# A change to a kernel

A Trainium2 kernel in Tile for eight cores. Each change is traced through the code before it is run; then its result is given, and at the end why.

## The inputs

From the reference program:

~~~python
kernel_name = 'mk_xattn_ffn_d1_seqx_r4_9a0e3e'
~~~

The reference program's inputs, by name, type and shape, before any split over the cores:

~~~text
x: bfloat16 [1, 2048, 256]
ctx_512: bfloat16 [1, 1601, 128]
L0_xattn_Wq: bfloat16 [256, 256]
L0_xattn_Wkv: bfloat16 [512, 128]
L0_xattn_Wo: bfloat16 [256, 256]
L0_ffn_kernel_router_DE: bfloat16 [256, 8]
L0_ffn_kernel_gating_EDF: bfloat16 [8, 256, 512]
L0_ffn_kernel_up_EDF: bfloat16 [8, 256, 512]
L0_ffn_kernel_down_EFD: bfloat16 [8, 512, 256]
~~~

## The kernel

This version passes the check below.

~~~python
import contextlib
import numpy as np
import concourse.bass as bass
from concourse import mybir
from concourse.masks import make_identity
from concourse.kernels.custom_comms.mesh import tile_mesh_allgather_device
F32 = mybir.dt.float32
BF = mybir.dt.bfloat16
ACT = mybir.ActivationFunctionType
ALU = mybir.AluOpType
T = 256
QB = 64
NB = T // QB
S = 1601
NJ = 12
E = 8
FF = 512
def input_shard_spec():
    return {"x": (None, ("core_a", "core_b", "hbm"), None)}
def _consts():
    c = np.zeros((128, 436), np.float32)
    p = np.arange(128)
    c[:, 0] = (p // 16) % 2 == 0
    c[:, 1] = (p // 16) % 2 == 1
    for h in range(8):
        c[:, 2 + h] = p // 16 == h
        c[:, 18 + 8 + h] = p // 16 == h
    for h in range(16):
        c[h, 34 + h % 2] = 1.0
        a = 164 + (h // 2) * 34 + (h % 2) * 17
        c[h, a:a + 17] = 1.0
    c[:, 36:164] = np.eye(128)
    return c
def kernel(tc, ins, outs):
    nc = tc.nc
    x_d = ins["x"][0]
    z_d = ins["ctx_512"][0]
    wq_d, wkv_d, wo_d = ins["L0_xattn_Wq"], ins["L0_xattn_Wkv"], ins["L0_xattn_Wo"]
    wr_d = ins["L0_ffn_kernel_router_DE"]
    wg_d, wu_d, wd_d = (ins["L0_ffn_kernel_gating_EDF"], ins["L0_ffn_kernel_up_EDF"],
                        ins["L0_ffn_kernel_down_EFD"])
    out_d = outs[0][0]
    const_d = nc.inline_tensor(_consts(), name="kconsts")
    with contextlib.ExitStack() as st:
        cp = st.enter_context(tc.sbuf_pool(name="cp", bufs=1))
        wk = st.enter_context(tc.sbuf_pool(name="wk", bufs=2))
        ptp = st.enter_context(tc.sbuf_pool(name="ptp", bufs=8))
        ps_s = st.enter_context(tc.psum_pool(name="ps_s", bufs=2))
        ps_o = st.enter_context(tc.psum_pool(name="ps_o", bufs=1))
        ps_g = st.enter_context(tc.psum_pool(name="ps_g", bufs=2))
        ps_m = st.enter_context(tc.psum_pool(name="ps_m", bufs=1))
        ET = mybir.EngineType
        st.enter_context(tc.manual_schedule(engines={ET.PE, ET.Activation, ET.DVE}))
        cst = cp.tile([128, 436], F32, name="cst")
        x_sb = cp.tile([128, 2, 256], BF, name="x_sb")
        z_sb = cp.tile([128, 13, 128], BF, name="z_sb")
        z64 = cp.tile([128, 128], BF, name="z64")
        wkv_sb = cp.tile([128, 4, 128], BF, name="wkv_sb")
        wq_sb = cp.tile([128, 2, 256], BF, name="wq_sb")
        wo_sb = cp.tile([128, 2, 256], BF, name="wo_sb")
        xr = x_d.rearrange("(t p) d -> p t d", p=128)
        wkvr = wkv_d.rearrange("(o p) l -> p o l", p=128)
        nc.sync.dma_start(out=x_sb[:, 0], in_=xr[:, 0])
        nc.scalar.dma_start(out=wkv_sb[:, 0], in_=wkvr[:, 0])
        nc.sync.dma_start(out=z_sb[:, 0:4, :], in_=z_d[0:512, :].rearrange("(p j) l -> p j l", p=128))
        nc.scalar.dma_start(out=wq_sb[:], in_=wq_d.rearrange("(o p) i -> p o i", p=128))
        nc.sync.dma_start(out=cst[:, 0:36], in_=const_d[:, 0:36])
        nc.sync.dma_start(out=z_sb[:, 4:12, :], in_=z_d[512:1536, :].rearrange("(p j) l -> p j l", p=128))
        nc.sync.dma_start(out=wkv_sb[:, 1:4], in_=wkvr[:, 1:4])
        nc.sync.dma_start(out=x_sb[:, 1], in_=xr[:, 1])
        nc.sync.dma_start(out=z64[0:64, :], in_=z_d[1536:1600, :])
        nc.sync.dma_start(out=z64[64:128, :], in_=z_d[1536:1600, :])
        nc.sync.dma_start(out=z_sb[0:1, 12, :], in_=z_d[1600:1601, :])
        nc.sync.dma_start(out=cst[:, 36:436], in_=const_d[:, 36:436])
        nc.sync.dma_start(out=wo_sb[:], in_=wo_d.rearrange("(o p) i -> p o i", p=128))
        x_res = cp.tile([64, NB, 256], BF, name="x_res")
        nc.sync.dma_start(out=x_res[:], in_=x_d.rearrange("(b p) d -> p b d", p=64))
        wr_b = cp.tile([128, 2, 8], BF, name="wr_b")
        nc.sync.dma_start(out=wr_b[:], in_=wr_d.rearrange("(k p) e -> p k e", p=128))
        wg = cp.tile([128, E, 2, FF], BF, name="wg")
        wu = cp.tile([128, E, 2, FF], BF, name="wu")
        wd = cp.tile([128, E, 4, 256], BF, name="wd")
        for e in range(E):
            nc.sync.dma_start(out=wg[:, e], in_=wg_d[e].rearrange("(k p) f -> p k f", p=128))
            nc.sync.dma_start(out=wu[:, e], in_=wu_d[e].rearrange("(k p) f -> p k f", p=128))
            nc.sync.dma_start(out=wd[:, e], in_=wd_d[e].rearrange("(f p) d -> p f d", p=128))
        zz = cp.tile([128, 512], BF, name="zz")
        nc.vector.memset(zz[:], 0.0)
        def warm(n, w=512):
            dum = ps_g.tile([128, 512], F32, name="dum", tag="g")
            for _ in range(n):
                nc.tensor.matmul(dum[:, 0:w], zz[:, 0:128], zz[:, 0:w])
        warm(5)
        tb = cp.tile([1, 1], F32, name="tb")
        nc.scalar.activation(tb[:], zz[0:1, 0:1], ACT.Exp)
        identb = cp.tile([128, 128], BF, name="identb")
        make_identity(nc, identb[:])
        ident = cst[:, 36:164]
        nhalf = cp.tile([128, 2], F32, name="nhalf")
        nc.gpsimd.memset(nhalf[:], -0.5)
        onesb = cp.tile([64, 128], BF, name="onesb")
        nc.gpsimd.memset(onesb[:], 1.0)
        V = cp.tile([128, NJ, 16, 17], BF, name="V")
        VL = cp.tile([128, 4, 2, 34], BF, name="VL")
        v1r = cp.tile([1, 16, 17], BF, name="v1r")
        def rstd_of(mv, n, w, out):
            ve = wk.tile([128, 2], F32, name="ve")
            nc.vector.tensor_scalar(ve[0:n, 0:w], mv, 1e-5, None, ALU.add)
            nc.gpsimd.tensor_tensor(out, ve[0:n, 0:w], nhalf[0:n, 0:w], ALU.pow)
        vcopy = nc.vector.tensor_copy
        acopy = nc.scalar.copy
        xn = cp.tile([128, 2, 256], BF, name="xn")
        ln = []
        for t in range(2):
            st1 = cp.tile([128, 6], F32, name=f"st1{t}")
            mv1 = cp.tile([128, 2], F32, name=f"mv1{t}")
            rs1 = cp.tile([128, 1], F32, name=f"rs1{t}")
            ln.append((st1, mv1, rs1))
        def ln_a(t):
            st1, mv1, rs1 = ln[t]
            nc.vector.bn_stats(st1[:], x_sb[:, t, :])
            nc.vector.bn_aggr(mv1[:], st1[:])
            rstd_of(mv1[:, 1:2], 128, 1, rs1[:])
        def ln_b(t):
            st1, mv1, rs1 = ln[t]
            nc.vector.tensor_scalar(xn[:, t, :], x_sb[:, t, :], mv1[:, 0:1], rs1[:], ALU.subtract, ALU.mult)
        wkvT = cp.tile([128, 512], BF, name="wkvT")
        wqT = cp.tile([128, 2, 256], BF, name="wqT")
        zT = cp.tile([128, 13 * 128], BF, name="zT")
        zT1 = cp.tile([128, 1], BF, name="zT1")
        KT = [cp.tile([128, 13 * 128], BF, name=f"KT{u}") for u in range(2)]
        K1 = [cp.tile([128, 1], F32, name=f"K1{u}") for u in range(2)]
        xnT = cp.tile([128, 2, 256], BF, name="xnT")
        Qp = [cp.tile([128, 2, T], BF, name=f"Qp{u}") for u in range(2)]
        Qz = [cp.tile([128, 4, 2, 128], BF, name=f"Qz{u}") for u in range(2)]
        for u in range(2):
            nc.gpsimd.memset(Qz[u][:], 0.0)
        def ztrans(c, eng):
            pz = ps_g.tile([128, 512], BF, name="pz", tag="g")
            for i in range(4):
                nc.tensor.transpose(pz[:, i * 128:(i + 1) * 128], z_sb[:, 4 * c + i, :], identb[:])
            eng(zT[:, c * 512:(c + 1) * 512], pz[:])
        def kproj(u, c, eng):
            pk = ps_g.tile([128, 512], F32, name="pk", tag="g")
            nc.tensor.matmul(pk[:], wkvT[:, u * 128:(u + 1) * 128], zT[:, c * 512:(c + 1) * 512])
            eng(KT[u][:, c * 512:(c + 1) * 512], pk[:])
        def vproj(j0, eng):
            pv = ps_g.tile([128, 2, 256], F32, name="pv", tag="g")
            for i in range(2):
                nc.tensor.matmul(pv[:, i, :], zT[:, (j0 + i) * 128:(j0 + i + 1) * 128], wkvT[:, 256:512])
            eng(V[:, j0:j0 + 2, :, 0:16], pv[:].rearrange("p i (h d) -> p i h d", d=16))
        def xtrans(t):
            px = ps_g.tile([128, 2, 128], BF, name="px", tag="g")
            for k in range(2):
                nc.tensor.transpose(px[:, k, :], xn[:, t, k * 128:(k + 1) * 128], identb[:])
            vcopy(xnT[:, :, t * 128:(t + 1) * 128], px[:])
        def qproj(u, t, split):
            ts = slice(t * 128, (t + 1) * 128)
            pqq = ps_g.tile([128, 128], F32, name="pqq", tag="g")
            for k in range(2):
                nc.tensor.matmul(pqq[:], wqT[:, k, u * 128:(u + 1) * 128], xnT[:, k, ts],
                                 start=(k == 0), stop=(k == 1))
            nc.vector.tensor_scalar(Qp[u][:, 0, ts], pqq[:], cst[:, 0:1], None, ALU.mult)
            if split:
                nc.scalar.mul(Qp[u][:, 1, ts], pqq[:], cst[:, 1:2])
            else:
                nc.vector.tensor_scalar(Qp[u][:, 1, ts], pqq[:], cst[:, 1:2], None, ALU.mult)
            if t == 0:
                for g in range(4):
                    rs = slice(32 * g, 32 * g + 32)
                    nc.gpsimd.tensor_copy(Qz[u][rs, g], Qp[u][rs, :, 0:128])
        ln_a(0)
        pw = ps_g.tile([128, 128], BF, name="pw", tag="g")
        nc.tensor.transpose(pw[:], wkv_sb[:, 0, :], identb[:])
        acopy(wkvT[:, 0:128], pw[:])
        warm(1)
        pz = ps_g.tile([128, 512], BF, name="pz0", tag="g")
        for i in range(4):
            nc.tensor.transpose(pz[:, i * 128:(i + 1) * 128], z_sb[:, i, :], identb[:])
        acopy(zT[:, 0:256], pz[:, 0:256])
        ln_b(0)
        vcopy(zT[:, 256:512], pz[:, 256:512])
        pq = ps_g.tile([128, 2, 256], BF, name="pq", tag="g")
        for k in range(2):
            for o in range(2):
                nc.tensor.transpose(pq[:, k, o * 128:(o + 1) * 128], wq_sb[:, o, k * 128:(k + 1) * 128], identb[:])
        vcopy(wqT[:], pq[:])
        xtrans(0)
        pk = ps_g.tile([128, 512], F32, name="pk0", tag="g")
        for i in range(2):
            nc.tensor.matmul(pk[:, 256 * i:256 * i + 256], wkvT[:, 0:128], zT[:, 256 * i:256 * i + 256])
        acopy(KT[0][:, 0:512], pk[:])
        qproj(0, 0, False)
        nc.gpsimd.memset(V[:, :, :, 16:17], 1.0)
        nc.gpsimd.memset(VL[:], 0.0)
        nc.gpsimd.memset(VL[0:64, :, 0, :].rearrange("p g (a c) -> p g a c", a=2)[:, :, :, 16:17], 1.0)
        nc.gpsimd.memset(VL[64:128, :, 1, :].rearrange("p g (a c) -> p g a c", a=2)[:, :, :, 16:17], 1.0)
        nc.gpsimd.memset(v1r[:], 1.0)
        wr = cp.tile([128, 2, 8], F32, name="wr")
        nc.gpsimd.tensor_copy(wr[:], wr_b[:])
        woT = cp.tile([128, 2, 256], BF, name="woT")
        wops = []
        for o in range(2):
            for par in range(2):
                wop = cp.tile([128, 8, 16], BF, name=f"wop{o}{par}")
                nc.gpsimd.tensor_copy(wop[:], wo_sb[:, o, :].rearrange("p (r a d) -> p r a d", a=2, d=16)[:, :, par, :])
                wops.append(wop)
        V1 = cp.tile([16, 272], BF, name="V1")
        P1 = cp.tile([16, NB, 2, QB], BF, name="P1")
        kbs = [cp.tile([128, 16], BF, name=f"kb{u}") for u in range(2)]
        def wkv_rest():
            pw = ps_g.tile([128, 384], BF, name="pwr", tag="g")
            for o in range(3):
                nc.tensor.transpose(pw[:, o * 128:(o + 1) * 128], wkv_sb[:, o + 1, :], identb[:])
            vcopy(wkvT[:, 128:512], pw[:])
        def left_t():
            pz = ps_g.tile([128, 256], BF, name="pz3", tag="g")
            nc.tensor.transpose(pz[:, 0:128], z64[:], identb[:])
            nc.tensor.transpose(pz[:, 128:129], z_sb[0:1, 12, :], identb[0:1, 0:1])
            vcopy(zT[:, 1536:1664], pz[:, 0:128])
            vcopy(zT1[:], pz[:, 128:129])
        def left_k():
            for u in range(2):
                pk = ps_g.tile([128, 65], F32, name="pk3", tag="g")
                nc.tensor.matmul(pk[:, 0:64], wkvT[:, u * 128:(u + 1) * 128], zT[:, 1536:1600])
                nc.tensor.matmul(pk[:, 64:65], wkvT[:, u * 128:(u + 1) * 128], zT1[:])
                vcopy(KT[u][:, 1536:1600], pk[:, 0:64])
                vcopy(K1[u][:], pk[:, 64:65])
                nc.vector.tensor_scalar(kbs[u][:], cst[:, 2 + 16 * u:18 + 16 * u], K1[u][:], None, ALU.mult)
        def left_v():
            pv = ps_g.tile([128, 256], F32, name="pv3", tag="g")
            nc.tensor.matmul(pv[:], zT[:, 1536:1664], wkvT[:, 256:512])
            for u in range(2):
                sl = slice(64 * u, 64 * u + 64)
                for a in range(2):
                    vcopy(VL[sl, :, u, 17 * a:17 * a + 16],
                          pv[sl, 128 * u:128 * u + 128].rearrange("p (g a d) -> p g a d", a=2, d=16)[:, :, a, :])
        def left_v1():
            pv1 = ps_g.tile([1, 256], F32, name="pv1", tag="g")
            nc.tensor.matmul(pv1[:], zT1[:], wkvT[:, 256:512])
            vcopy(v1r[:, :, 0:16], pv1[:].rearrange("p (h d) -> p h d", d=16))
        def left_v1b():
            pv1b = ps_g.tile([16, 272], F32, name="pv1b", tag="g")
            nc.tensor.matmul(pv1b[:], onesb[0:1, 0:16], v1r[:].rearrange("p h d -> p (h d)"))
            nc.vector.tensor_tensor(V1[:], pv1b[:], cst[0:16, 164:436], ALU.mult)
        def wo_t(o):
            pw2 = ps_g.tile([128, 2, 128], BF, name="pw2", tag="g")
            for par in range(2):
                nc.tensor.transpose(pw2[:, par, :], wops[2 * o + par][:].rearrange("p r d -> p (r d)"), identb[:])
            vcopy(woT[:, :, o * 128:(o + 1) * 128], pw2[:])
        p1 = cp.tile([16, T], F32, name="p1")
        def key1_s():
            ps1 = ps_g.tile([16, 256], F32, name="ps1", tag="g")
            n = 0
            for u in range(2):
                for par in range(2):
                    nc.tensor.matmul(ps1[:], kbs[u][:], Qp[u][:, par, :], start=(n == 0), stop=(n == 3))
                    n += 1
            nc.scalar.activation(p1[:], ps1[:], ACT.Exp, scale=0.25)
            for par in range(2):
                nc.vector.tensor_scalar(P1[:, :, par, :], p1[:].rearrange("p (b q) -> p b q", b=NB),
                                        cst[0:16, 34 + par:35 + par], None, ALU.mult)
        def prologue_rest():
            for f in (lambda: ztrans(1, vcopy), wkv_rest, lambda: kproj(0, 1, vcopy), lambda: ztrans(2, vcopy),
                      lambda: kproj(0, 2, vcopy), lambda: vproj(0, vcopy), lambda: vproj(2, vcopy),
                      lambda: qproj(1, 0, False), lambda: kproj(1, 0, vcopy), lambda: vproj(4, vcopy),
                      lambda: vproj(6, vcopy), lambda: kproj(1, 1, vcopy), lambda: vproj(8, vcopy),
                      lambda: vproj(10, vcopy), left_t, lambda: kproj(1, 2, vcopy), lambda: ln_a(1),
                      left_k, lambda: ln_b(1), left_v, left_v1, lambda: xtrans(1), left_v1b,
                      lambda: qproj(0, 1, False), lambda: qproj(1, 1, False), lambda: wo_t(0), lambda: wo_t(1),
                      key1_s):
                f()
                yield
        def chain(b, o_ps, ctx):
            r = wk.tile([128, 8], F32, name="r")
            on = wk.tile([128, 8, 16], F32, name="on")
            for a in range(2):
                sl = slice(64 * a, 64 * a + 64)
                nc.vector.reciprocal(r[sl, :], o_ps[sl, :, 17 * a + 16])
                nc.vector.tensor_tensor(on[sl, :, :], o_ps[sl, :, 17 * a:17 * a + 16],
                                        r[sl, :].unsqueeze(2).to_broadcast([64, 8, 16]), ALU.mult)
            for _ in range(2):
                yield
            pt = ps_m.tile([128, 128], F32, name="pt", tag="m")
            nc.tensor.transpose(pt[:], on[:].rearrange("p r d -> p (r d)"), ident)
            oT = wk.tile([128, 2, 128], BF, name="oT")
            vcopy(oT[:, 0, :], pt[:])
            nc.vector.tensor_tensor(oT[:, 1, :], pt[:], oT[:, 0, :], ALU.subtract)
            for _ in range(2):
                yield
            pw3 = ps_m.tile([64, 256], F32, name="pw3", tag="m")
            n = 0
            for hl in range(2):
                for a in range(2):
                    nc.tensor.matmul(pw3[:], oT[:, hl, 64 * a:64 * a + 64], woT[:, a, :], start=(n == 0), stop=(n == 3))
                    n += 1
            x1 = wk.tile([64, 256], F32, name="x1")
            nc.vector.tensor_tensor(x1[:], pw3[:], x_res[:, b, :], ALU.add)
            st2 = wk.tile([64, 6], F32, name="st2")
            mv2 = wk.tile([64, 2], F32, name="mv2")
            rs2 = wk.tile([64, 1], F32, name="rs2")
            nc.vector.bn_stats(st2[:], x1[:])
            nc.vector.bn_aggr(mv2[:], st2[:])
            rstd_of(mv2[:, 1:2], 64, 1, rs2[:])
            xn2 = wk.tile([64, 256], F32, name="xn2")
            nc.vector.tensor_scalar(xn2[:], x1[:], mv2[:, 0:1], rs2[:], ALU.subtract, ALU.mult)
            for _ in range(4):
                yield
            px2 = ps_m.tile([128, 2, 64], F32, name="px2", tag="m")
            for k in range(2):
                nc.tensor.transpose(px2[:, k, :], xn2[:, k * 128:(k + 1) * 128], cst[0:64, 36:100])
            xT = wk.tile([128, 2, 64], F32, name="xT")
            xTb = wk.tile([128, 2, 64], BF, name="xTb")
            vcopy(xT[:], px2[:])
            vcopy(xTb[:], px2[:])
            for _ in range(2):
                yield
            pr = ps_m.tile([64, 8], F32, name="pr", tag="m")
            for k in range(2):
                nc.tensor.matmul(pr[:], xT[:, k, :], wr[:, k, :], start=(k == 0), stop=(k == 1))
            lg = wk.tile([64, 8], F32, name="lg")
            vcopy(lg[:], pr[:])
            m8 = wk.tile([64, 8], F32, name="m8")
            nc.vector.max(m8[:], lg[:])
            nm = wk.tile([64, 1], F32, name="nm")
            nc.vector.tensor_scalar(nm[:], m8[:, 0:1], -1.0, None, ALU.mult)
            for _ in range(2):
                yield
            pe = wk.tile([64, 8], F32, name="pe")
            sm = wk.tile([64, 1], F32, name="sm")
            nc.scalar.activation(pe[:], lg[:], ACT.Exp, bias=nm[:], accum_out=sm[:])
            rr = wk.tile([64, 1], F32, name="rr")
            nc.vector.reciprocal(rr[:], sm[:])
            for _ in range(2):
                yield
            ep = wk.tile([64, 8], F32, name="ep")
            nc.scalar.activation(ep[:], pe[:], ACT.Exp, scale=rr[:])
            me = wk.tile([64, 8], F32, name="me")
            s2 = wk.tile([64, 1], F32, name="s2")
            nc.vector.scalar_tensor_tensor(me[:], lg[:], m8[:, 1:2], ep[:], ALU.is_ge, ALU.mult, accum_out=s2[:])
            r2 = wk.tile([64, 1], F32, name="r2")
            nc.vector.reciprocal(r2[:], s2[:])
            w = wk.tile([64, 8], BF, name="w")
            nc.vector.tensor_scalar(w[:], me[:], r2[:], 0.5, ALU.mult, ALU.mult)
            wdg = wk.tile([64, 8, 64], BF, name="wdg")
            nc.vector.tensor_tensor(wdg[:], identb[0:64, 0:64].unsqueeze(1).to_broadcast([64, 8, 64]),
                                    w[:].unsqueeze(2).to_broadcast([64, 8, 64]), ALU.mult)
            for _ in range(4):
                yield
            pwb = ps_m.tile([128, 8, 64], F32, name="pwb", tag="m")
            nc.tensor.matmul(pwb[:].rearrange("p e t -> p (e t)"), onesb[:], wdg[:].rearrange("p e t -> p (e t)"))
            xw = wk.tile([128, 2, 8, 64], BF, name="xw")
            for k in range(2):
                nc.vector.tensor_tensor(xw[:, k], pwb[:], xTb[:, k, :].unsqueeze(1).to_broadcast([128, 8, 64]), ALU.mult)
            ctx.update(x1=x1, xTb=xTb, xw=xw)
            for _ in range(2):
                yield
        every = cp.tile([64, NB, 8, 256], BF, name="every")
        def experts(b, ctx):
            x1, xTb, xw = ctx["x1"], ctx["xTb"], ctx["xw"]
            fresh = b + 2 not in d_tiles
            if fresh:
                pd = ps_o.tile([128, 400], F32, name="od", tag="o")[:, 272:400].rearrange("p (r c) -> p r c", c=64)
            else:
                pd = d_tiles[b + 2]
            tail = b >= NB - 2
            if tail:
                done = []
            hs = {}
            pgs = {}
            def gate(e):
                pgs[e] = ps_g.tile([128, 2, 4, 64], F32, name="pg", tag="g")
                for f in range(4):
                    for k in range(2):
                        nc.tensor.matmul(pgs[e][:, 0, f, :], wg[:, e, k, f * 128:(f + 1) * 128], xTb[:, k, :],
                                         start=(k == 0), stop=(k == 1))
            def up(e):
                for f in range(4):
                    for k in range(2):
                        nc.tensor.matmul(pgs[e][:, 1, f, :], wu[:, e, k, f * 128:(f + 1) * 128], xw[:, k, e, :],
                                         start=(k == 0), stop=(k == 1))
            def tanh(e):
                th = wk.tile([128, 4, 64], F32, name="th", bufs=3)
                nc.scalar.activation(th[:], pgs[e][:, 0], ACT.Tanh, scale=0.5)
                return th
            def prod(e, th):
                pg = pgs.pop(e)
                a = wk.tile([128, 4, 64], F32, name="a")
                nc.vector.scalar_tensor_tensor(a[:], th[:], 1.0, pg[:, 0], ALU.add, ALU.mult)
                h = wk.tile([128, 4, 64], BF, name="h", bufs=4)
                nc.vector.tensor_tensor(h[:], a[:], pg[:, 1], ALU.mult)
                hs[e] = h
            def down(e):
                h = hs.pop(e)
                for dd in range(2):
                    for f in range(4):
                        nc.tensor.matmul(pd[:, dd, :], wd[:, e, f, dd * 128:(dd + 1) * 128], h[:, f, :],
                                         start=(fresh and e == 0 and f == 0 and dd == 0), stop=(e == E - 1 and f == 3),
                                         skip_group_check=True)
            th = None
            for e in range(E):
                gate(e)
                yield
                if th is not None:
                    prod(e - 1, th)
                up(e)
                th = tanh(e)
                yield
                if e >= 2:
                    down(e - 2)
                yield
            prod(E - 1, th)
            down(E - 2)
            yield
            down(E - 1)
            ds = wk.tile([128, 2, 64], F32, name="ds")
            vcopy(ds[:], pd)
            yield
            yield
            pf = ps_m.tile([64, 256], F32, name="pf", tag="m")
            for dd in range(2):
                nc.tensor.transpose(pf[:, dd * 128:(dd + 1) * 128], ds[:, dd, :], ident)
            Y = wk.tile([64, 256], BF, name="Y")
            nc.vector.tensor_tensor(Y[:], pf[:], x1[:], ALU.add)
            tile_mesh_allgather_device(tc, every[:, b], Y[:], "R p f -> S p R f",
                                       replica_groups=[list(range(8))])
            nc.sync.dma_start(out=out_d.rearrange("(r b p) d -> b p r d", r=8, p=64)[b], in_=every[:, b])
            yield
        slots = [(b, s) for b in range(NB) for s in range(25)]
        banks = [(k, g) for k in range(25) for g in range(4)]
        tiles = [banks[i:i + 2] for i in range(0, 100, 2)]
        o_tiles = {}
        d_tiles = {}
        left = {b: 100 for b in range(NB)}
        started = set()
        def scores(tl, full=False):
            ps = ps_s.tile([128, 2, 4, 2, 64], F32, name="ps", tag="s")
            for i in range(4):
                for bi, (k, g) in enumerate(tl):
                    b, s = slots[4 * k + i]
                    rows = slice(32 * g, 32 * g + 32)
                    if full and s < 24:
                        u, j = divmod(s, 12)
                        nc.tensor.matmul(ps[:, bi, i], KT[u][:, j * 128:(j + 1) * 128],
                                         Qz[u][:, g, :, b * QB:(b + 1) * QB])
                    elif full:
                        for u in range(2):
                            nc.tensor.matmul(ps[64 * u:64 * u + 64, bi, i], KT[u][:, 1536:1600],
                                             Qz[u][:, g, :, b * QB:(b + 1) * QB], tile_position=(0, 64 * u))
                    elif s < 24:
                        u, j = divmod(s, 12)
                        nc.tensor.matmul(ps[:, bi, i], KT[u][rows, j * 128:(j + 1) * 128],
                                         Qp[u][rows, :, b * QB:(b + 1) * QB], tile_position=(32 * g, 0))
                    else:
                        for u in range(2):
                            nc.tensor.matmul(ps[64 * u:64 * u + 64, bi, i], KT[u][rows, 1536:1600],
                                             Qp[u][rows, :, b * QB:(b + 1) * QB], tile_position=(32 * g, 64 * u))
            pt = ptp.tile([128, 2, 4, 128], BF, name="ptile")
            nc.scalar.activation(pt[:].rearrange("p a b c -> p (a b c)"), ps[:].rearrange("p a b c d -> p (a b c d)"),
                                 ACT.Exp, scale=0.25)
            return pt
        pend = []
        cur_b = [0]
        def av(b, s, g, pslot):
            if b not in o_tiles:
                od = ps_o.tile([128, 400], F32, name="od", tag="o")
                o_tiles[b] = od[:, 0:272].rearrange("p (r c) -> p r c", c=34)
                d_tiles[b] = od[:, 272:400].rearrange("p (r c) -> p r c", c=64)
            o = o_tiles[b]
            first = b not in started
            started.add(b)
            if s < 24:
                u, j = divmod(s, 12)
                pr = 4 * u + g
                nc.tensor.matmul(o[:, pr, :], pslot,
                                 V[:, j, 2 * pr:2 * pr + 2, :].rearrange("p a c -> p (a c)"),
                                 start=first, stop=False, skip_group_check=True)
            else:
                nc.tensor.matmul(o.rearrange("p (u g) c -> p u g c", u=2)[:, :, g, :], pslot,
                                 VL[:, g, :, :], start=False, stop=False, skip_group_check=True)
            left[b] -= 1
            if left[b] == 0:
                nc.tensor.matmul(o.rearrange("p r c -> p (r c)"),
                                 P1[:, b].rearrange("p a q -> p (a q)"),
                                 V1[:], start=False, stop=True, skip_group_check=True)
        def av_push(tl, pt):
            for bi, (k, g) in enumerate(tl):
                for i in range(4):
                    b, s = slots[4 * k + i]
                    pend.append((b, s, g, pt[:, bi, i, :]))
        def av_run():
            b = cur_b[0]
            rest = []
            for it in pend:
                if it[0] == b:
                    av(*it)
                else:
                    rest.append(it)
            pend[:] = rest
            if left[b] == 0:
                block_done(b)
                cur_b[0] = min(b + 1, NB - 1)
        chains = [prologue_rest()]
        ffns = []
        active = []
        ctxs = []
        def step(q):
            while q:
                try:
                    next(q[0])
                    return
                except StopIteration:
                    q.pop(0)
        def block_done(b):
            ctx = {}
            def go():
                yield from chain(b, o_tiles[b], ctx)
                ffns.append(experts(b, ctx))
            c = go()
            next(c)
            chains.append(c)
        n_t = len(tiles)
        hist = []
        credit = 0.0
        na = 0
        nfr = 0
        for ti in range(n_t + 2):
            if ti < n_t:
                full = 14 <= ti < 24 and not active
                hist.append((tiles[ti], scores(tiles[ti], full)))
            step(chains)
            credit += 2.2
            lag = 5 if ti < 12 else max(2, 5 - (ti - 10) // 2)
            for half in range(2):
                while active and credit >= (1.0 if half else 2.0):
                    step(active)
                    credit -= 1.0
                if not active:
                    credit = 0.0
                if half:
                    break
                while na <= ti - lag:
                    av_push(*hist[na])
                    na += 1
                if cur_b[0] == 3 and 3 not in d_tiles:
                    while active:
                        step(active)
                av_run()
                if ti == n_t + 1:
                    av_run()
                if ffns and not active and nfr + 2 in d_tiles:
                    nfr += 1
                    active.append(ffns.pop(0))
                step(chains)
        active += ffns
        ffns.clear()
        while chains or active or ffns:
            step(chains)
            active += ffns
            ffns.clear()
            step(active)
            step(active)
~~~

## The check

Each version is built for the chip and then run in the instruction-level simulator with its race detector on. The run must end, and the outputs must be finite and agree with the reference within bounds. A version can fail by a data race, a semaphore race, a deadlock, NaN or inf, wrong values, a read of memory that it has not written, or a refusal by the build. The simulator fills memory that was never written with NaN and refuses most reads of bytes that still belong to an earlier tile. Tile gives a tile its slot at its first write; tiles of one tag take their slots in the order in which the code first writes them, while other ready work may be reordered; a deadlock over slots is found when the kernel is built.

## Change 1, to the kernel above

~~~diff
--- before.py
+++ after.py
@@ -44,7 +44,7 @@
     with contextlib.ExitStack() as st:
         cp = st.enter_context(tc.sbuf_pool(name="cp", bufs=1))
         wk = st.enter_context(tc.sbuf_pool(name="wk", bufs=2))
-        ptp = st.enter_context(tc.sbuf_pool(name="ptp", bufs=8))
+        ptp = st.enter_context(tc.sbuf_pool(name="ptp", bufs=12))
         ps_s = st.enter_context(tc.psum_pool(name="ps_s", bufs=2))
         ps_o = st.enter_context(tc.psum_pool(name="ps_o", bufs=1))
         ps_g = st.enter_context(tc.psum_pool(name="ps_g", bufs=2))
@@ -132,7 +132,7 @@
         K1 = [cp.tile([128, 1], F32, name=f"K1{u}") for u in range(2)]
         xnT = cp.tile([128, 2, 256], BF, name="xnT")
         Qp = [cp.tile([128, 2, T], BF, name=f"Qp{u}") for u in range(2)]
-        Qz = [cp.tile([128, 4, 2, 128], BF, name=f"Qz{u}") for u in range(2)]
+        Qz = [cp.tile([128, 4, 2, T], BF, name=f"Qz{u}") for u in range(2)]
         for u in range(2):
             nc.gpsimd.memset(Qz[u][:], 0.0)
         def ztrans(c, eng):
@@ -165,10 +165,9 @@
                 nc.scalar.mul(Qp[u][:, 1, ts], pqq[:], cst[:, 1:2])
             else:
                 nc.vector.tensor_scalar(Qp[u][:, 1, ts], pqq[:], cst[:, 1:2], None, ALU.mult)
-            if t == 0:
-                for g in range(4):
-                    rs = slice(32 * g, 32 * g + 32)
-                    nc.gpsimd.tensor_copy(Qz[u][rs, g], Qp[u][rs, :, 0:128])
+            for g in range(4):
+                rs = slice(32 * g, 32 * g + 32)
+                nc.gpsimd.tensor_copy(Qz[u][rs, g, :, ts], Qp[u][rs, :, ts])
         ln_a(0)
         pw = ps_g.tile([128, 128], BF, name="pw", tag="g")
         nc.tensor.transpose(pw[:], wkv_sb[:, 0, :], identb[:])
@@ -279,15 +278,13 @@
                 nc.vector.reciprocal(r[sl, :], o_ps[sl, :, 17 * a + 16])
                 nc.vector.tensor_tensor(on[sl, :, :], o_ps[sl, :, 17 * a:17 * a + 16],
                                         r[sl, :].unsqueeze(2).to_broadcast([64, 8, 16]), ALU.mult)
-            for _ in range(2):
-                yield
+            yield
             pt = ps_m.tile([128, 128], F32, name="pt", tag="m")
             nc.tensor.transpose(pt[:], on[:].rearrange("p r d -> p (r d)"), ident)
             oT = wk.tile([128, 2, 128], BF, name="oT")
             vcopy(oT[:, 0, :], pt[:])
             nc.vector.tensor_tensor(oT[:, 1, :], pt[:], oT[:, 0, :], ALU.subtract)
-            for _ in range(2):
-                yield
+            yield
             pw3 = ps_m.tile([64, 256], F32, name="pw3", tag="m")
             n = 0
             for hl in range(2):
@@ -302,10 +299,10 @@
             nc.vector.bn_stats(st2[:], x1[:])
             nc.vector.bn_aggr(mv2[:], st2[:])
             rstd_of(mv2[:, 1:2], 64, 1, rs2[:])
+            yield
             xn2 = wk.tile([64, 256], F32, name="xn2")
             nc.vector.tensor_scalar(xn2[:], x1[:], mv2[:, 0:1], rs2[:], ALU.subtract, ALU.mult)
-            for _ in range(4):
-                yield
+            yield
             px2 = ps_m.tile([128, 2, 64], F32, name="px2", tag="m")
             for k in range(2):
                 nc.tensor.transpose(px2[:, k, :], xn2[:, k * 128:(k + 1) * 128], cst[0:64, 36:100])
@@ -313,8 +310,7 @@
             xTb = wk.tile([128, 2, 64], BF, name="xTb")
             vcopy(xT[:], px2[:])
             vcopy(xTb[:], px2[:])
-            for _ in range(2):
-                yield
+            yield
             pr = ps_m.tile([64, 8], F32, name="pr", tag="m")
             for k in range(2):
                 nc.tensor.matmul(pr[:], xT[:, k, :], wr[:, k, :], start=(k == 0), stop=(k == 1))
@@ -324,17 +320,17 @@
             nc.vector.max(m8[:], lg[:])
             nm = wk.tile([64, 1], F32, name="nm")
             nc.vector.tensor_scalar(nm[:], m8[:, 0:1], -1.0, None, ALU.mult)
-            for _ in range(2):
-                yield
+            yield
             pe = wk.tile([64, 8], F32, name="pe")
             sm = wk.tile([64, 1], F32, name="sm")
             nc.scalar.activation(pe[:], lg[:], ACT.Exp, bias=nm[:], accum_out=sm[:])
+            yield
             rr = wk.tile([64, 1], F32, name="rr")
             nc.vector.reciprocal(rr[:], sm[:])
-            for _ in range(2):
-                yield
+            yield
             ep = wk.tile([64, 8], F32, name="ep")
             nc.scalar.activation(ep[:], pe[:], ACT.Exp, scale=rr[:])
+            yield
             me = wk.tile([64, 8], F32, name="me")
             s2 = wk.tile([64, 1], F32, name="s2")
             nc.vector.scalar_tensor_tensor(me[:], lg[:], m8[:, 1:2], ep[:], ALU.is_ge, ALU.mult, accum_out=s2[:])
@@ -345,87 +341,85 @@
             wdg = wk.tile([64, 8, 64], BF, name="wdg")
             nc.vector.tensor_tensor(wdg[:], identb[0:64, 0:64].unsqueeze(1).to_broadcast([64, 8, 64]),
                                     w[:].unsqueeze(2).to_broadcast([64, 8, 64]), ALU.mult)
-            for _ in range(4):
-                yield
+            yield
             pwb = ps_m.tile([128, 8, 64], F32, name="pwb", tag="m")
             nc.tensor.matmul(pwb[:].rearrange("p e t -> p (e t)"), onesb[:], wdg[:].rearrange("p e t -> p (e t)"))
             xw = wk.tile([128, 2, 8, 64], BF, name="xw")
             for k in range(2):
                 nc.vector.tensor_tensor(xw[:, k], pwb[:], xTb[:, k, :].unsqueeze(1).to_broadcast([128, 8, 64]), ALU.mult)
             ctx.update(x1=x1, xTb=xTb, xw=xw)
-            for _ in range(2):
-                yield
+            yield
         every = cp.tile([64, NB, 8, 256], BF, name="every")
-        def experts(b, ctx):
-            x1, xTb, xw = ctx["x1"], ctx["xTb"], ctx["xw"]
-            fresh = b + 2 not in d_tiles
-            if fresh:
-                pd = ps_o.tile([128, 400], F32, name="od", tag="o")[:, 272:400].rearrange("p (r c) -> p r c", c=64)
-            else:
-                pd = d_tiles[b + 2]
-            tail = b >= NB - 2
-            if tail:
-                done = []
-            hs = {}
-            pgs = {}
-            def gate(e):
-                pgs[e] = ps_g.tile([128, 2, 4, 64], F32, name="pg", tag="g")
+        class Experts:
+            def __init__(self, b, ctx):
+                self.b, self.x1, self.xTb, self.xw = b, ctx["x1"], ctx["xTb"], ctx["xw"]
+                self.pd = None
+                self.next = 0
+                self.q_tanh, self.q_prod, self.q_down = [], [], []
+            def gate_up(self, half, pool=None):
+                if half == 0:
+                    if pool is None:
+                        self.pg = ps_g.tile([128, 2, 4, 64], F32, name="pg", tag="g")
+                    else:
+                        self.pg = pool.tile([128, 2, 4, 2, 64], F32, name="pg", tag="s")[:, 0].rearrange(
+                            "p (a f) c q -> p a (f c) q", a=2)
+                e, pg = self.next, self.pg
                 for f in range(4):
                     for k in range(2):
-                        nc.tensor.matmul(pgs[e][:, 0, f, :], wg[:, e, k, f * 128:(f + 1) * 128], xTb[:, k, :],
-                                         start=(k == 0), stop=(k == 1))
-            def up(e):
-                for f in range(4):
-                    for k in range(2):
-                        nc.tensor.matmul(pgs[e][:, 1, f, :], wu[:, e, k, f * 128:(f + 1) * 128], xw[:, k, e, :],
-                                         start=(k == 0), stop=(k == 1))
-            def tanh(e):
+                        if half == 0:
+                            nc.tensor.matmul(pg[:, 0, f, :], wg[:, e, k, f * 128:(f + 1) * 128], self.xTb[:, k, :],
+                                             start=(k == 0), stop=(k == 1))
+                        else:
+                            nc.tensor.matmul(pg[:, 1, f, :], wu[:, e, k, f * 128:(f + 1) * 128], self.xw[:, k, e, :],
+                                             start=(k == 0), stop=(k == 1))
+                if half == 1:
+                    self.next += 1
+                    self.q_tanh.append((e, pg))
+            def tanh(self, it):
+                e, pg = it
                 th = wk.tile([128, 4, 64], F32, name="th", bufs=3)
-                nc.scalar.activation(th[:], pgs[e][:, 0], ACT.Tanh, scale=0.5)
-                return th
-            def prod(e, th):
-                pg = pgs.pop(e)
+                nc.scalar.activation(th[:], pg[:, 0], ACT.Tanh, scale=0.5)
+                self.q_prod.append((e, pg, th))
+            def prod(self, it):
+                e, pg, th = it
                 a = wk.tile([128, 4, 64], F32, name="a")
                 nc.vector.scalar_tensor_tensor(a[:], th[:], 1.0, pg[:, 0], ALU.add, ALU.mult)
                 h = wk.tile([128, 4, 64], BF, name="h", bufs=4)
                 nc.vector.tensor_tensor(h[:], a[:], pg[:, 1], ALU.mult)
-                hs[e] = h
-            def down(e):
-                h = hs.pop(e)
+                self.q_down.append((e, h))
+            def down(self, it):
+                e, h = it
+                if self.pd is None:
+                    self.fresh = self.b + 2 not in d_tiles
+                    if self.fresh:
+                        od = ps_o.tile([128, 400], F32, name="od", tag="o")
+                        self.pd = od[:, 272:400].rearrange("p (r c) -> p r c", c=64)
+                    else:
+                        self.pd = d_tiles[self.b + 2]
                 for dd in range(2):
                     for f in range(4):
-                        nc.tensor.matmul(pd[:, dd, :], wd[:, e, f, dd * 128:(dd + 1) * 128], h[:, f, :],
-                                         start=(fresh and e == 0 and f == 0 and dd == 0), stop=(e == E - 1 and f == 3),
-                                         skip_group_check=True)
-            th = None
-            for e in range(E):
-                gate(e)
+                        nc.tensor.matmul(self.pd[:, dd, :], wd[:, e, f, dd * 128:(dd + 1) * 128], h[:, f, :],
+                                         start=(self.fresh and e == 0 and f == 0 and dd == 0),
+                                         stop=(e == E - 1 and f == 3), skip_group_check=True)
+                if e == E - 1:
+                    fins.append(self.finish())
+                    next(fins[-1])
+            def idle(self):
+                return self.next == E and not (self.q_tanh or self.q_prod or self.q_down)
+            def finish(self):
+                b = self.b
+                ds = wk.tile([128, 2, 64], F32, name="ds")
+                vcopy(ds[:], self.pd)
                 yield
-                if th is not None:
-                    prod(e - 1, th)
-                up(e)
-                th = tanh(e)
+                pf = ps_m.tile([64, 256], F32, name="pf", tag="m")
+                for dd in range(2):
+                    nc.tensor.transpose(pf[:, dd * 128:(dd + 1) * 128], ds[:, dd, :], ident)
+                Y = wk.tile([64, 256], BF, name="Y")
+                nc.vector.tensor_tensor(Y[:], pf[:], self.x1[:], ALU.add)
+                tile_mesh_allgather_device(tc, every[:, b], Y[:], "R p f -> S p R f",
+                                           replica_groups=[list(range(8))])
+                nc.sync.dma_start(out=out_d.rearrange("(r b p) d -> b p r d", r=8, p=64)[b], in_=every[:, b])
                 yield
-                if e >= 2:
-                    down(e - 2)
-                yield
-            prod(E - 1, th)
-            down(E - 2)
-            yield
-            down(E - 1)
-            ds = wk.tile([128, 2, 64], F32, name="ds")
-            vcopy(ds[:], pd)
-            yield
-            yield
-            pf = ps_m.tile([64, 256], F32, name="pf", tag="m")
-            for dd in range(2):
-                nc.tensor.transpose(pf[:, dd * 128:(dd + 1) * 128], ds[:, dd, :], ident)
-            Y = wk.tile([64, 256], BF, name="Y")
-            nc.vector.tensor_tensor(Y[:], pf[:], x1[:], ALU.add)
-            tile_mesh_allgather_device(tc, every[:, b], Y[:], "R p f -> S p R f",
-                                       replica_groups=[list(range(8))])
-            nc.sync.dma_start(out=out_d.rearrange("(r b p) d -> b p r d", r=8, p=64)[b], in_=every[:, b])
-            yield
         slots = [(b, s) for b in range(NB) for s in range(25)]
         banks = [(k, g) for k in range(25) for g in range(4)]
         tiles = [banks[i:i + 2] for i in range(0, 100, 2)]
@@ -455,6 +449,8 @@
                         for u in range(2):
                             nc.tensor.matmul(ps[64 * u:64 * u + 64, bi, i], KT[u][rows, 1536:1600],
                                              Qp[u][rows, :, b * QB:(b + 1) * QB], tile_position=(32 * g, 64 * u))
+            return ps
+        def expo(ps):
             pt = ptp.tile([128, 2, 4, 128], BF, name="ptile")
             nc.scalar.activation(pt[:].rearrange("p a b c -> p (a b c)"), ps[:].rearrange("p a b c d -> p (a b c d)"),
                                  ACT.Exp, scale=0.25)
@@ -500,10 +496,8 @@
             if left[b] == 0:
                 block_done(b)
                 cur_b[0] = min(b + 1, NB - 1)
-        chains = [prologue_rest()]
-        ffns = []
-        active = []
-        ctxs = []
+        jobs = prologue_rest()
+        chains, ffns, fins = [], [], []
         def step(q):
             while q:
                 try:
@@ -515,48 +509,77 @@
             ctx = {}
             def go():
                 yield from chain(b, o_tiles[b], ctx)
-                ffns.append(experts(b, ctx))
+                ffns.append(Experts(b, ctx))
             c = go()
             next(c)
             chains.append(c)
+        def chain_step():
+            if chains:
+                try:
+                    next(chains[0])
+                except StopIteration:
+                    chains.pop(0)
         n_t = len(tiles)
-        hist = []
+        pts = []
         credit = 0.0
         na = 0
-        nfr = 0
         for ti in range(n_t + 2):
+            x = ffns[0] if ffns and ffns[0].b + 2 in d_tiles else None
+            busy = x is not None and x.next < E
             if ti < n_t:
-                full = 14 <= ti < 24 and not active
-                hist.append((tiles[ti], scores(tiles[ti], full)))
-            step(chains)
-            credit += 2.2
+                ps = scores(tiles[ti], full=(ti >= 2 and not busy))
+            next(jobs, None)
+            n_prod = n_down = 0
+            if x is not None:
+                n_prod, n_down = len(x.q_prod), len(x.q_down)
+                while x.q_tanh:
+                    x.tanh(x.q_tanh.pop(0))
+            if ti < n_t:
+                pts.append((tiles[ti], expo(ps)))
+            chain_step()
+            step(fins)
+            new = False
+            if x is not None:
+                for _ in range(n_prod):
+                    x.prod(x.q_prod.pop(0))
+                for _ in range(n_down):
+                    x.down(x.q_down.pop(0))
+                credit += 0.9
+                if x.next < E and credit >= 1.0:
+                    new = True
+                    credit -= 1.0
+                    x.gate_up(0)
             lag = 5 if ti < 12 else max(2, 5 - (ti - 10) // 2)
-            for half in range(2):
-                while active and credit >= (1.0 if half else 2.0):
-                    step(active)
-                    credit -= 1.0
-                if not active:
-                    credit = 0.0
-                if half:
-                    break
-                while na <= ti - lag:
-                    av_push(*hist[na])
-                    na += 1
-                if cur_b[0] == 3 and 3 not in d_tiles:
-                    while active:
-                        step(active)
+            while na <= ti - lag:
+                av_push(*pts[na])
+                na += 1
+            cb = cur_b[0]
+            if cb < 3 or cb in d_tiles or not any(f.b == cb - 3 for f in ffns):
                 av_run()
-                if ti == n_t + 1:
-                    av_run()
-                if ffns and not active and nfr + 2 in d_tiles:
-                    nfr += 1
-                    active.append(ffns.pop(0))
-                step(chains)
-        active += ffns
-        ffns.clear()
-        while chains or active or ffns:
-            step(chains)
-            active += ffns
-            ffns.clear()
-            step(active)
-            step(active)
+            if ti == n_t + 1:
+                av_run()
+            next(jobs, None)
+            if new:
+                x.gate_up(1)
+            if x is not None and x.idle():
+                ffns.pop(0)
+                credit = 0.0
+        while chains or ffns or fins:
+            x = ffns[0] if ffns else None
+            chain_step()
+            step(fins)
+            if x is not None:
+                n_prod, n_down = len(x.q_prod), len(x.q_down)
+                while x.q_tanh:
+                    x.tanh(x.q_tanh.pop(0))
+                for _ in range(n_prod):
+                    x.prod(x.q_prod.pop(0))
+                if x.next < E:
+                    pool = ps_s if x.next % 2 else None
+                    x.gate_up(0, pool)
+                    chain_step()
+                    x.gate_up(1, pool)
+                for _ in range(n_down):
+                    x.down(x.q_down.pop(0))
+                if x.idle():
+                    ffns.pop(0)
~~~

### Trace

1. The diff in order.
 - `ptp` goes from 8 to 12 slots.
 - `Qz[u]` widens to T columns, and `qproj` now copies both t halves on GpSimd.
 - `chain` goes to single yields, with extra yields placed after `rs2`, after `sm` and after `ep`.
 - The generator `experts` becomes class `Experts` with queues `q_tanh`, `q_prod`, `q_down`. `pd` is taken lazily at the first `down`, and `finish` goes on the list `fins`.
 - `scores` returns `ps`; `expo` writes `ptile`.
 - The driver loop is rewritten: `jobs`, `chain_step`, `step(fins)`, a credit of 0.9 per trip, a new guard for block 3, and a tail in which `gate_up` may borrow a slot of tag "s".

2. Space. `ptile` is 2·4·128·2 = 2048 bytes, so four more slots add 8 KiB; `Qz` adds 2 KiB per u, 4 KiB in all. The large tiles are `wg`, `wu`, `wd` and `every` at 16 KiB each, and the others are a few KiB each. The growth is small against the SBUF partition.

3. Are the `Qz`, `KT` and `wkvT` bytes written before the earlier `full` use (`ti >= 2`)? Jobs run two per trip, at indices 2·ti and 2·ti+1.
 - ti=2 scores k=1, slots 4..7, u=0, which needs `kproj(0,1)`, index 2, run at ti=1.
 - ti=6 scores k=3, s=12, u=1, which needs `qproj(1,0)`, index 7 (ti=3), and `kproj(1,0)`, index 8 (ti=4).
 - s=24 comes at ti=12; `left_k` is index 17 (ti=8).
 - b=2 begins at k=12, ti=24; `qproj(1,1)`, index 24, runs at ti=12.

 All producers precede their readers. The copy `Qz[u][rs, g, :, ts]` takes [32,2,128] from a matching slice on the same partitions, SBUF to SBUF, which is legal for GpSimd. The memset before it zeroes the rest.

4. When do blocks finish? `lag` is 3 at ti=15 and 2 from ti=16.
 - Block 0's last slot, 24, is in k=6, tiles 12 and 13. At ti=16 `na <= 14` pushes tile 13, so block 0 is done at ti=16.
 - Block 1's slot 49 is in k=12, tile 25, done at ti=27.
 - Block 2's slot 74 is in k=18, tile 37, done at ti=39.

 `key1_s`, index 27, runs at ti=13, ahead of block 0's final matmul with `P1`.

5. Chain steps. The new `chain` has eleven yields: after `on`, `oT`, `rs2`, `xn2`, `xTb`, `nm`, `sm`, `rr`, `ep`, `wdg` and `xw`. `block_done` takes the first at once; each later trip takes one in `chain_step()`. Chain 0 has call 1 at ti=16 and call 12 at ti=27, where `ffns.append(Experts(b, ctx))` runs and the chain is popped. Chain 1 has call 1 at ti=27 and call 12 at ti=38. Chain 2 has call 1 at ti=39, call 2 at ti=40 and call 3 at ti=41. At ti=39 the list is empty before chain 2 is appended, so nothing delays it.

6. The `od` tile, tag "o", one slot. Block 1's is first written at ti=17, after chain 0's reads in call 1 at ti=16. Block 2's is written at ti=28, after chain 1's call 1 at ti=27. Block 3's must follow the last use of `d_tiles[2]` by Experts(0). The guard `not any(f.b == cb - 3 for f in ffns)` holds back `av_run` while Experts(0) is listed, so that order depends on when it is popped.

7. Experts(0) by trip. `d_tiles[2]` appears in `av_run` at ti=28, so x is set from ti=29. Credit is 0.9 at ti=29 and starts nothing. At ti=30 it is 1.8 and starts e0, leaving 0.8; then 1.7, 1.6 and so on to 1.1 at ti=37, which starts e7. For e7, `tanh` is at ti=38. `n_prod` was counted before that, so `prod` is at ti=39. `n_down` was counted before `prod`, so `down` is at ti=40. That `down` appends `finish()` and calls `next(fins[-1])`, which emits only the `ds` copy. At the end of ti=40 the object is idle and popped. `av_run` was skipped at ti=40 and allocates block 3's `od` at ti=41, after the `ds` copy. The "o" slot is therefore in order.

8. `ptile` slots: does the skipped `av_run` hold too many? Tile 36 carries block 3 items and is consumed at ti=41. At that point `expo` has written tile 41, six tiles in use at most out of 12. This closes.

9. `wk` has two slots per tag, and `x1` lives until `finish` reads it in `nc.vector.tensor_tensor(Y[:], pf[:], self.x1[:], ALU.add)`. Is block 0's `x1` read before block 2's `x1` is written? The three tiles share tag "x1", and block 2's needs block 0's slot. Block 2's write is `nc.vector.tensor_tensor(x1[:], pw3[:], x_res[:, b, :], ALU.add)`, in call 3 of chain 2, at ti=41. Block 0's last read is in the second step of its `finish`. In ti=40 `step(fins)` ran before the `down` that created that generator, so the second step also falls at ti=41.

10. Within ti=41 the lines are `chain_step()` and then `step(fins)`. So the code writes `x1` of block 2 first and reads `x1` of block 0 in `Y` afterwards. Both are DVE instructions, and DVE is named in `tc.manual_schedule(engines={ET.PE, ET.Activation, ET.DVE})`. In program order the write waits for a slot whose release waits for a later instruction of the same engine.

11. Could reordering on DVE rescue it? `Y` needs `pf`, tag "m" of `ps_m`, `bufs=1`. `pw3` of chain 2 carries the same tag and is first written earlier in the code, at the same ti=41, so `pf` gets the slot only after `pw3` is released. `pw3` is released by its reader, the `x1` add of block 2. That add needs the `x1` slot, which needs `Y`, which needs `pf`. The cycle is `x1`(2) → `Y`(0) → `pf`(0) → `pw3`(2) → `x1`(2), and it stands even without strict DVE order.

12. Remaining places. Borrowing in the tail, `[:, 0]` of [128,2,4,2,64] is [128,4,2,64], and the rearrange yields [128,2,4,64], one bank of 2 KiB; shapes agree with `pg`. `xTb` and `xw` of block 2 are written at calls 5 and 11, ti=43 and ti=49, after Experts(0)'s last `gate_up` at ti=37, so those slots are in order.

13. Weighing. Operands, shapes and producers check out. The slot cycle at ti=41 follows from fixed Python counts and holds on every schedule. It is met while the kernel is built, before any value is computed. The forecast is a deadlock over the `x1` and "m" slots.

Verdict before the run: it deadlocks (chance of passing: 4 in 100).

### Result

The version deadlocked.

~~~text
concourse.bass_interp.DeadlockException: Deadlock detected!
Tile pf_1599 (needed by I-1600, InstMatmult from kernel.py::416) is waiting for a slot of tag 'm' of pool 'ps_m' (bufs=1); all of that tag's slots are held by pw3_1584.
Tile x1_1589 (needed by I-1590, InstTensorTensor from kernel.py::295) is waiting for a slot of tag 'x1' (without tag= or offset=, a tile's tag is its name) of pool 'wk' (bufs=2); all of that tag's slots are held by x1_1053, x1_773.
If the tiles on a line above must be live at the same time, raise bufs= for their tag or give some of them another tag.
Core 0, ins I-1594, InstBNStats from kernel.py::299 deadlocked waiting for instruction I-1590, InstTensorTensor from kernel.py::295 to complete in instruction I-1594
Core 0, ins I-1595, InstBNStatsAggregate from kernel.py::300 deadlocked waiting for instruction I-1594, InstBNStats from kernel.py::299 to complete in instruction I-1595
Core 0, ins I-1597, InstTensorScalarPtr from kernel.py::108 deadlocked waiting for instruction I-1595, InstBNStatsAggregate from kernel.py::300 to complete in instruction I-1597
Core 0, ins I-1598, InstTensorTensor from kernel.py::109 deadlocked waiting for instruction I-1597, InstTensorScalarPtr from kernel.py::108 to complete in instruction I-1598
Core 0, ins I-1601, InstMatmult from kernel.py::416 deadlocked waiting for instruction I-1600, InstMatmult from kernel.py::416 to start in instruction I-1601
Core 0, ins I-1603, InstTensorTensor from kernel.py::418 deadlocked waiting for instruction I-1601, InstMatmult from kernel.py::416 to complete in instruction I-1603
Core 0, ins I-1603, InstTensorTensor from kernel.py::418 deadlocked waiting for instruction I-1600, InstMatmult from kernel.py::416 to complete in instruction I-1603
Core 0, ins I-1603, InstTensorTensor from kernel.py::418 deadlocked waiting for instruction I-1597, InstTensorScalarPtr from kernel.py::108 to start in instruction I-1603
[cut]
~~~

## Trying a fix

Steps 9 to 11 found this. `x1_1589` is block 2's, blocked by `x1_1053` and `x1_773`; `pf_1599` is block 0's, behind `pw3_1584`. At the tail's second pass `x1` of block 3 likewise precedes block 1's `Y`, so a third slot serves both, where swapping two calls would not.

~~~diff
--- before.py
+++ after.py
@@ -292,5 +292,5 @@
                     nc.tensor.matmul(pw3[:], oT[:, hl, 64 * a:64 * a + 64], woT[:, a, :], start=(n == 0), stop=(n == 3))
                     n += 1
-            x1 = wk.tile([64, 256], F32, name="x1")
+            x1 = wk.tile([64, 256], F32, name="x1", bufs=3)
             nc.vector.tensor_tensor(x1[:], pw3[:], x_res[:, b, :], ALU.add)
             st2 = wk.tile([64, 6], F32, name="st2")
@@ -557,5 +557,5 @@
             if cb < 3 or cb in d_tiles or not any(f.b == cb - 3 for f in ffns):
                 av_run()
-            if ti == n_t + 1:
+            if ti == n_t + 1 and pend:
                 av_run()
             next(jobs, None)
~~~

Three slots let block 2 write at once; block 3 reuses block 0's, read by `Y` at ti=41. They cost 1 KiB more. At ti=51 the first `av_run` finishes block 3 and the second started it again: that duplicate's `xTb` would need block 2's slot before gate 7, behind its own `pr`, another cycle. The `pend` test removes it. Other tags release before reuse; the gathers remain the main uncertainty. Chance of passing: 88 in 100.

The patched version passed the check.

The run confirms that the two edits together remove the deadlock for the check; neither hunk ran alone, and the patched version was not run on a chip. The patch cures the fault without added order and keeps the whole change; it gives up 1 KiB of each SBUF partition. The `pend` test drops only a repeat of block 3's chain and experts. The kernel before the change has the same second `av_run()` without that test, repeats block 3 and passes; the same test would remove the repeat there.

## Why change 1 failed

A tag deadlocks when its next tile needs the slot of an earlier tile whose last read itself waits for that tile's first write, through its engine's order or through another tag. One slot more than the earlier tiles that the code has still to read at that write avoids this. `bufs=2` of `wk` gave `x1` two, and the passing kernel kept within it because `while active: step(active)` emitted `Y` in trip 40, before chain 2's fifth call wrote `x1` in trip 41. The change moved `Y` into `finish`, emitted after `chain_step()`.

By count there is a second fault, which no run showed alone. In the last trip the first `av_run()` finishes block 3, and the second finds `left[b] == 0` and calls `block_done` again. A repeat alone need not deadlock, but here it takes slots in an order that closes a cycle. With two `xTb` slots the repeat's copy waits for block 2's gates of e6 and e7, while its `pr` stands before e7's gate on PE and waits for that copy to free tag "m".

On a chip. The build stops while the instructions are being ordered, so no program exists and nothing reaches a chip.

The trace in hindsight. The verdict before the run was right and the cause is the real one. Step 7 decided it by dating Experts(0)'s last `down` to trip 40, with step 5 putting chain 2's third call in trip 41; steps 9 to 11 closed the circle. Recounted: eleven yields in `chain`; blocks done in trips 16, 27 and 39; credit starting e0 in trip 30 and e7 in trip 37; chain 2's calls 5 and 11 in trips 43 and 49. All agree. Step 9's two slots per tag is only the default of `wk`, since `th` has `bufs=3` and `h` has `bufs=4`, and nothing turns on that.

The trace stopped at the first deadlock: it did not follow `x1` into the tail loop, where block 3 meets block 1's `Y`, nor the second `av_run()` of the last trip.

To carry over. When a consumer's last step is split off and emitted later than before, count by trips how many tiles of each tag it still reads are live when the next block first writes that tag. Check too whether that last step needs a slot from a tag which the next block has already taken. Carry the count through the tail loop, and where a block is started twice, count the slots of the repeat as well.
